# A change to a kernel

A Trainium2 kernel in raw Bass. Each change is traced through the code before it is run; then its result is given, and at the end why.

## The inputs

From the reference program:

~~~python
kernel_name = 'mk_seq_preln_d4_jaxref_r8_1ccb7e'
~~~

The reference program's inputs, by name, type and shape:

~~~text
L0_attn_x: float32 [8, 256, 128]
L0_attn_q_w: float32 [128, 128]
L0_attn_q_b: float32 [128]
L0_attn_k_w: float32 [128, 128]
L0_attn_k_b: float32 [128]
L0_attn_v_w: float32 [128, 128]
L0_attn_v_b: float32 [128]
L0_attn_o_w: float32 [128, 128]
L0_attn_o_b: float32 [128]
L0_ffn_w_gate: float32 [352, 128]
L0_ffn_w_up: float32 [352, 128]
L0_ffn_w_down: float32 [128, 352]
L1_attn_W_in: float32 [4, 512, 128]
L1_attn_conv_w: float32 [4, 256, 4]
L1_attn_conv_b: float32 [4, 256]
L1_attn_W_x: float32 [4, 40, 256]
L1_attn_W_dt: float32 [4, 256, 8]
L1_attn_b_dt: float32 [4, 256]
L1_attn_A_log: float32 [4, 256, 16]
L1_attn_Dp: float32 [4, 256]
L1_attn_W_out: float32 [4, 128, 256]
L1_attn_ln_w: float32 [4, 128]
L1_attn_ln_b: float32 [4, 128]
L1_ffn_w1_w: float32 [512, 128]
L1_ffn_w1_s: float32 [512]
L1_ffn_w2_w: float32 [512, 128]
L1_ffn_w2_s: float32 [512]
L1_ffn_h1_w: float32 [512, 512]
L1_ffn_h1_s: float32 [512]
L1_ffn_h2_w: float32 [512, 512]
L1_ffn_h2_s: float32 [512]
L1_ffn_w3_w: float32 [128, 512]
L1_ffn_w3_s: float32 [128]
L2_attn_w_attn: float32 [384, 128]
L2_attn_w_proj: float32 [128, 128]
L2_ffn_gate_w: float32 [8, 128]
L2_ffn_gate_b: float32 [8]
L2_ffn_w1: float32 [8, 512, 128]
L2_ffn_b1: float32 [8, 512]
L2_ffn_w2: float32 [8, 128, 512]
L2_ffn_b2: float32 [8, 128]
L3_attn_A_param: float32 [128]
L3_attn_B_vec: float32 [128]
L3_attn_C_vec: float32 [128]
L3_attn_D_vec: float32 [128]
L3_attn_W_proj: float32 [128, 128]
L3_attn_b_proj: float32 [128]
L3_attn_gamma: float32 [128]
L3_attn_beta: float32 [128]
L3_ffn_W_up: float32 [512, 128]
L3_ffn_W_down: float32 [128, 512]
L3_ffn_W_q: float32 [512, 128]
L3_ffn_keys: float32 [4, 64, 2, 64]
L3_ffn_down_embed: float32 [512, 128]
L3_ffn_up_embed: float32 [512, 128]
~~~

## The kernel

This version passes the check below. Parts that the changes do not touch are left out, as marked.

~~~python
from contextlib import ExitStack
import numpy as np
import concourse.bass as bass
from concourse import mybir
F32 = mybir.dt.float32
BF16 = mybir.dt.bfloat16
I32 = mybir.dt.int32
U32 = mybir.dt.uint32
ALU = mybir.AluOpType
ACT = mybir.ActivationFunctionType
AX = mybir.AxisListType
NT = 16
CH = 256
# ... lines 14 to 18 left out
        self.eng, self.fn, self.deps, self.cost, self.table = eng, fn, deps, cost, table
        self.tok, self.end, self.dma, self.rank, self.before = None, 0.0, None, 0.0, None
# ... lines 21 to 27 left out
class Eng:
    def __init__(self, name, sem, base, each):
        self.name, self.sem, self.n, self.ops, self.seen = name, sem, 0, [], {}
        self.base, self.each, self.t, self.table = base, each, 0.0, None
# ... lines 32 to 40 left out
    def emit(self, op):
# ... lines 42 to 45 left out
        for d in op.deps:
            sem, v = d.tok
            if self.seen.get(sem.name, 0) < v:
                self.seen[sem.name] = v
                self.ops.append(lambda e, sem=sem, v=v: e.wait_ge(sem.sem, v))
        self.t = op.end = start + op.cost
        fn = op.fn
        if op.dma:
# ... lines 54 to 56 left out
            self.ops.append(lambda e: fn(e).then_inc(sem.sem, 16))
        else:
            self.n += 1
            op.tok = (self, self.n)
            self.ops.append(lambda e: fn(e).then_inc(self.sem, 1))
# ... lines 62 to 70 left out
class Line:
    now, all = None, []
    def __init__(self):
        self.q, self.at = {}, {}
    def put(self, op):
        q = self.q.setdefault(op.eng.name, [])
        op.before = q[-1] if q else None
        q.append(op)
        Line.all.append(op)
def merge(lines):
# ... lines 81 to 85 left out
    while left:
# ... lines 87 to 101 left out
        _, ln, name, op = best
# ... lines 103 to 107 left out
        self.t, self.free = t, []
class Place:
    def __init__(self, mem, size, banks, vz=None, ring_sems=None):
        self.mem, self.size, self.banks, self.at, self.k = mem, size, banks, 0, 0
# ... lines 112 to 114 left out
    def get(self, *shape, dt=F32):
        n = 1
        for s in shape:
            n *= s
        words = n if dt != BF16 else (n + 1) // 2
        assert self.at + words <= self.size, (self.at, words, self.size)
        a = self.mem[:, self.at:self.at + words]
        self.at += words + (words & 1)
        if dt != F32:
            a = a.bitcast(dt)
        return shaped(a, shape)
    def bank(self):
        b = self.banks[self.k % len(self.banks)]
        self.k += 1
        return b
# ... lines 130 to 141 left out
        for _ in range(4):
# ... lines 143 to 163 left out
CONST, NCONST = cols([("ident", 128), ("hm", 16), ("ones4", 4, 32), ("ones1", 4, 32), ("tri", 128),
# ... lines 165 to 170 left out
L1F, NL1F = cols([("s1", 4), ("s2", 4), ("h1s", 4), ("h2s", 4), ("w3s", 128)])
L2A, NL2A = cols([("q", 128), ("k", 128), ("v", 128), ("proj", 128)])
MO, NMO = cols([("gw", 8), ("gb", 8), ("b1", 8, 4), ("b2", 128)])
L3A, NL3A = cols([("a", 1), ("b", 1), ("c", 1), ("d", 1), ("proj", 128), ("pb", 128), ("gamma", 128), ("beta", 128)])
L3F, NL3F = cols([("up", 512), ("down", 4, 128), ("q", 512), ("keys", 4, 128), ("de", 512), ("ue", 4, 128)])
def program(nc, ap, upto=99):
    with ExitStack() as ctx:
        def sb(name, shape, dt=F32):
            return ctx.enter_context(nc.sbuf_tensor(name, shape, dt))
        def sem(name):
            return ctx.enter_context(nc.semaphore(name))
        PE = Eng("pe", sem("s_pe"), 0.02, 4.2 / 2400)
        D = Eng("dve", sem("s_dve"), 0.09, 1 / 960)
# ... lines 184 to 191 stand in the diff
        setup = Line()
        Line.all = []
        Line.now = setup
        X = sb("X", [128, NT, 128])
        xin = ap["x"].rearrange("(i p) f -> p i f", p=128)
        packs = {}
        def load_pack(name, spec, n):
            t = sb("w_" + name, [128, n])
            packs[name] = (t, spec, SP.load(t[:, :], ap[name], DmaSem("d_" + name, sem("d_" + name)), nbytes=512 * n))
        load_pack("const", CONST, NCONST)
        x_sem = [DmaSem(f"d_x{i}", sem(f"d_x{i}")) for i in range(4)]
        def load_x(i):
            return SP.load(X[:, 4 * i:4 * i + 4, :], xin[:, 4 * i:4 * i + 4, :], x_sem[i], nbytes=1 << 18)
# ... lines 205 to 211 left out
        for name, spec, n in (("mb", MB, 4 * NMB), ("l1f", L1F, NL1F),
                              ("l2a", L2A, NL2A), ("mo", MO, NMO), ("l3a", L3A, NL3A), ("l3f", L3F, NL3F)):
            load_pack(name, spec, n)
        def w(pack, name, base=0):
            t, spec, _ = packs[pack]
            at, n, shape = spec[name]
            return shaped(t[:, base + at:base + at + n], shape)
        def wt(pack):
            return packs[pack][2]
        ident, hm, tri, bd = (w("const", n) for n in ("ident", "hm", "tri", "bd"))
# ... lines 222 to 227 left out
        wdT = sb("wdT", [128, 3, 128])
        Aneg = sb("Aneg", [128, 4, 32])
        Apow = sb("Apow", [128, 256])
        Wrev = sb("Wrev", [128, 256])
        asg = sb("asg", [128, 12])
        banks = [Bank(ctx.enter_context(nc.psum_tensor(f"ps{i}", [128, 512], F32))) for i in range(8)]
        def ring_sems(name):
            return [DmaSem(f"d_{name}{i}", sem(f"d_{name}{i}")) for i in range(RING)]
        def place(name, size, bk):
# ... lines 237 to 244 stand in the diff
            done[c] = last[T] = [t]
        t_mh = P(lambda e: e.memset(mhalf[:, :], -0.5), n=2)
        t_on = P(lambda e: e.memset(onesF[:, :], 1.0), n=256)
        t_xsp = {}
        for M in Ms:
# ... lines 250 to 256 stand in the diff
            n = nb * 16
            x3 = x.rearrange("p (b k) -> p b k", k=16)
            am, sc, inv = (T.get(nb) for _ in range(3))
            t = D(lambda e: e.tensor_reduce(am, x3, AX.X, ALU.max, apply_absolute_value=True), dep, n=n)
            t1 = D(lambda e: e.tensor_scalar(sc, am, 1.0 / 6.0, 1e-12, ALU.mult, ALU.max), t, n=nb)
            t = D(lambda e: e.reciprocal(inv, sc), t1, n=nb)
            t = D(lambda e: e.tensor_scalar(inv, inv, 1.0 - 2.0 ** -22, None, ALU.mult), t, n=nb)
            t = D(lambda e: e.tensor_tensor(x3, x3, bc(inv.unsqueeze(2), nb, 16), ALU.mult), t, n=n)
            t2 = D(lambda e: e.tensor_single_scalar(tmp.bitcast(I32), x.bitcast(I32), 0x7F800000, ALU.bitwise_and), t, n=n // 2)
            t2 = D(lambda e: e.tensor_scalar(tmp, tmp, 1.0, 1.5 * 2.0 ** 22, ALU.max, ALU.mult), t2, n=n // 2)
            t = D(lambda e: e.tensor_tensor(x, x, tmp, ALU.add), t2, n=n)
            t = D(lambda e: e.tensor_tensor(x, x, tmp, ALU.subtract), t, n=n)
            return D(lambda e: e.tensor_tensor(x3, x3, bc(sc.unsqueeze(2), nb, 16), ALU.mult), t, n=n)
        def setup_ffn0(T):
            T.reset()
            tq = quant(T, wq4, 70, T.get(1120), t_l0f)
            out = []
            for dst, at in ((wgT, 0), (wuT, 384)):
                b = T.bank()
                for i in range(3):
                    n = 128 if i < 2 else 96
                    t = PE(lambda e, b=b, i=i, n=n, at=at: e.transpose(
                        b.t[:, i * 128:i * 128 + n], wq4[0:n, at + i * 128:at + i * 128 + 128], ident[0:n, 0:n]),
                        tq, b.free, wt("const"), n=80)
                t = A(lambda e, b=b, dst=dst: e.copy(dst[:, :], b.t[:, 0:352]), t, n=352)
                b.free = [t]
                out.append(t)
            b = T.bank()
            for i in range(3):
                n = 128 if i < 2 else 96
                t = PE(lambda e, b=b, i=i, n=n: e.transpose(
                    b.t[0:n, i * 128:i * 128 + 128], wq4[:, 768 + i * 128:768 + i * 128 + n], ident), b.free, n=80)
            t1 = A(lambda e, b=b: e.copy(wdT[:, 0:2, :], b.t[:, 0:256].rearrange("p (a b) -> p a b", a=2)), t, n=256)
            t2 = A(lambda e, b=b: e.copy(wdT[0:96, 2, :], b.t[0:96, 256:384]), n=128)
            b.free = [t1, t2]
            return out + [t2]
# ... lines 293 to 298 left out
        def setup_l3a():
# ... lines 300 to 303 left out
            ta = D(lambda e: e.memset(Apow[:, 0:1], 1.0), n=1)
            tw = D(lambda e: e.tensor_tensor(Wrev[:, 255:256], bp, cp, ALU.mult), wt("l3a"), n=1)
            for k in range(8):
                n = 1 << k
                ta = D(lambda e, n=n, k=k: e.tensor_scalar(Apow[:, n:2 * n], Apow[:, 0:n], asg[:, k:k + 1], None, ALU.mult),
                       ta, t, n=n)
# ... lines 310 to 321 left out
        def turn(T, xn, dst, toks, scale=1.0, bias=0.0):
# ... lines 323 to 337 left out
        def X2(c):
            return X[:, 2 * c:2 * c + 2, :]
        def ps2(b):
            return b.t[:, 0:CH].rearrange("p (a b) -> p a b", a=2)
        def row(a):
            return bc(a.unsqueeze(1), 2, 128)
        def add_x(c, b, t, *more):
            t = D(lambda e: e.tensor_tensor(X2(c), ps2(b), X2(c), ALU.add), t, *more, n=CH)
            b.free = [t]
            return t
        def spread_v(T, v, tv, dep):
            v4 = v.rearrange("p i (g j e) -> p i g j e", g=4, j=4)
            return [P(lambda e, j=j: e.tensor_copy(
# ... lines 351 to 353 left out
        def count_spikes(cur, acc, out, t, n):
            t = D(lambda e: e.tensor_scalar(acc, cur, STEPS[0], None, ALU.is_gt), t, n=n // 2)
            for k in range(1, 4):
                to = acc if k < 3 else out
                t = D(lambda e, k=k, to=to: e.scalar_tensor_tensor(to, cur, STEPS[k], acc, ALU.is_gt, ALU.add), t, n=n)
            return t
        def l0_attn(T, c, done):
            T.reset()
            xn, xT = T.get(2, 128), T.get(CH)
# ... lines 363 to 369 stand in the diff
            b = T.bank()
            for i, name in enumerate(("q", "k")):
                t = PE(lambda e, i=i, name=name: e.matmul(b.t[:, i * CH:i * CH + CH], w("l0a", name), xT, start=True, stop=True),
                       tx, b.free, wt("l0a"), n=CH)
            t = [A(lambda e, i=i, name=name: e.activation(cur[:, i, :], b.t[:, i * CH:i * CH + CH], ACT.Identity,
                                                          bias=w("l0a", name + "b")), t, n=CH) for i, name in enumerate(("q", "k"))]
            b.free = t
            tq = count_spikes(cur, acc, qk, t, 512)
            qT, kT = qk[:, 0, :], qk[:, 1, :]
            bv = T.bank()
            for i in range(2):
                t = PE(lambda e, i=i: e.matmul(bv.t[:, i * 128:i * 128 + 128], xT[:, i * 128:i * 128 + 128], w("l0a", "v"),
                                               start=True, stop=True), tx, bv.free, n=128)
            vt, va = xn, T.get(2, 128)
            t = D(lambda e: e.tensor_tensor(vt, ps2(bv), row(w("l0a", "vb")), ALU.add), t, tx, n=CH)
# ... lines 385 to 387 left out
            NK = 6
            km = [T.get(CH, dt=BF16) for _ in range(NK)]
            kfree = [None] * NK
            yT, r = cur[:, 0, :], cur[:, 1, :]
            pfree = [None] * NP
            SC = 1.0 / (16.0 * float(np.sqrt(8.0)))
            nb = T.bank()
            others = [x for x in T.banks if x is not nb]
            count = [0]
            def scores(j):
                out = []
                for g in range(4):
                    h, n = 4 * g + j, count[0]
                    count[0] += 1
                    bk, kk, s = others[n % len(others)], n % NK, n % NP
                    tm = D(lambda e, h=h, kk=kk: e.tensor_scalar(km[kk], kT, hm[:, h:h + 1], None, ALU.mult), tq, kfree[kk], n=CH // 4)
                    for kt in range(2):
                        t = PE(lambda e, bk=bk, kt=kt, kk=kk: e.matmul(
                            bk.t[:, kt * CH:kt * CH + CH], km[kk][:, kt * 128:kt * 128 + 128], qT, start=True, stop=True),
                            tm, bk.free, n=CH // 4)
                    kfree[kk] = t
                    t = A(lambda e, s=s, bk=bk: e.activation(Pr[s], bk.t[:, :], ACT.Exp, scale=SC), t, pfree[s], table="exp")
                    bk.free = [t]
                    out.append((s, t))
                return out
            def pv(j, ps):
                for kt in range(2):
                    for what in range(2):
                        for g in range(4):
                            s, t = ps[g]
                            lhs = T.vz[:, kt, j, 32 * g:32 * g + 32] if what == 0 else ones4[:, j, :]
                            last = PE(lambda e, s=s, lhs=lhs, g=g, what=what, kt=kt: e.matmul(
                                nb.t[32 * g:32 * g + 32, what * CH:what * CH + CH], lhs, Pr[s][:, kt * CH:kt * CH + CH],
                                start=(j == 0 and kt == 0 and what == 0), stop=(j == 3 and kt == 1),
                                skip_group_check=True), t, tvz, nb.free, n=CH // 4)
# ... lines 423 to 425 left out
            prev = scores(0)
            for j in range(4):
                if NP >= 8:
                    nxt = scores(j + 1) if j < 3 else None
                    t = pv(j, prev)
                else:
                    t = pv(j, prev)
                    nxt = scores(j + 1) if j < 3 else None
                prev = nxt
# ... lines 435 to 440 left out
        def l0_ffn(T, c, done, tw):
            T.reset()
            xn, tmp, xT, h, htmp = T.get(2, 128), T.get(CH), T.get(CH), T.get(2, 352), T.get(704)
# ... lines 444 to 448 left out
            for i in range(2):
                bg, bu = T.bank(), T.bank()
                lhs = xT[:, i * 128:i * 128 + 128]
                t1 = PE(lambda e, bg=bg, lhs=lhs: e.matmul(bg.t[:, 0:352], lhs, wgT[:, :], start=True, stop=True), tx, tw, bg.free, n=352)
                t2 = PE(lambda e, bu=bu, lhs=lhs: e.matmul(bu.t[:, 0:352], lhs, wuT[:, :], start=True, stop=True), bu.free, n=352)
                gi = g[i]
                t1 = A(lambda e, gi=gi, bg=bg: e.activation(gi, bg.t[:, 0:352], ACT.Silu), t1, n=352, table="silu")
                bg.free = [t1]
                t2 = D(lambda e, i=i, gi=gi, bu=bu: e.tensor_tensor(h[:, i, :], bu.t[:, 0:352], gi, ALU.mult), t1, t2, n=352)
                bu.free = [t2]
                th.append(t2)
            tq = quant(T, h.rearrange("p a b -> p (a b)"), 44, htmp, th)
# ... lines 461 to 477 left out
        R = [TS.get(2, 2, CH) for _ in range(4)]
# ... lines 479 to 482 left out
        def mamba(T, c, done, ready):
# ... lines 484 to 494 left out
            def front(l, t_h):
# ... lines 496 to 541 left out
                tv = [A(lambda e, b=b, half=half: e.activation(v[:, half, :], b.t[:, half * CH:half * CH + CH], ACT.Identity,
                                                               bias=m("bdt")[:, half:half + 1]), t, n=CH) for half in range(2)]
# ... lines 544 to 547 left out
                tdt = D(lambda e: e.scalar_tensor_tensor(dt, v, 0.0, ex, ALU.max, ALU.add), t)
                tdu = D(lambda e: e.tensor_tensor(dtu, dt, u, ALU.mult), tdt, tu)
# ... lines 550 to 552 left out
                ts = D(lambda e: e.tensor_tensor(R1[64:128, :], XD[64:128, :], S[64:128, :], ALU.subtract), ts, twdt, n=CH)
                ts = D(lambda e: e.tensor_copy(S[64:128, :], R1[64:128, :]), ts, n=CH // 2)
                ts = D(lambda e: e.tensor_tensor(S[96:128, :], R1[96:128, :], S[96:128, :], ALU.subtract), ts, n=CH)
                return tdt, tdu, tu, tz, ts
            def scan(l, tdt, tdu, ts):
# ... lines 558 to 577 left out
                for g in range(8):
# ... lines 579 to 582 left out
                    for k in range(4):
                        at = 4 * g + k
                        t1 = A(lambda e, k=k, r=r, q=q, half=half, l=l, at=at: e.activation(dA[r][:, k, :], R[q][:, half, 0, :], ACT.Exp,
                                                                                 scale=Aneg[:, l, at:at + 1]),
                               tr[q], fA[r], ready, n=336, table="exp")
                    E = P if g in BY_POOL else D
                    t2 = E(lambda e, s=s, q=q, half=half: e.tensor_tensor(G[s], bc(R[q][:, half, 1, :].unsqueeze(1), 4, CH), Br, ALU.mult),
# ... lines 590 to 592 left out
                    t3 = D(lambda e, s=s, r=r: e.tensor_tensor_scan(line(G[s]), line(dA[r]), line(G[s]), 0.0, ALU.mult, ALU.add),
                           t1, t2, n=1024)
                    fA[r] = t3
                    E = D if g in BY_DVE else P
                    t4 = E(lambda e, s=s: e.tensor_tensor(G[s], G[s], Cr, ALU.mult), t3, trep, n=1024)
# ... lines 598 to 609 left out
            def tail(l, t, tu, tz):
# ... lines 611 to 613 left out
                for half in range(2):
                    ty.append(D(lambda e, half=half: e.scalar_tensor_tensor(
                        y[:, half, :], u[:, half, :], m("dp")[:, half:half + 1], yb.t[:, half * CH:half * CH + CH],
                        ALU.mult, ALU.add), t, n=CH))
                yb.free = ty
                t = YZ(lambda e: e.tensor_tensor(y, y, z, ALU.mult), ty, tz)
                b = bank()
                for i in range(2):
                    for k in range(2):
                        t1 = PE(lambda e, b=b, i=i, k=k: e.matmul(b.t[:, i * 128:i * 128 + 128], y[:, k, i * 128:i * 128 + 128],
                                                                  m("wout")[:, k, :], start=k == 0, stop=k == 1), t, b.free, n=128)
                t = D(lambda e, b=b: e.tensor_tensor(Hs, ps2(b), Hs, ALU.add), t1, n=CH)
                b.free = [t]
                return t
            for l in range(4):
                tdt, tdu, tu, tz, ts = front(l, t_h)
                yield
                t = scan(l, tdt, tdu, ts)
                yield
                t_h = tail(l, t, tu, tz)
            t = D(lambda e: e.tensor_tensor(X2(c), X2(c), Hs, ALU.add), t_h, n=CH)
            done_with(T, c, t)
        def l1_ffn(T, c, done):
# ... lines 637 to 644 stand in the diff
                if n < NCH:
                    k = n % NR1
                    tw.append(SP.load(ring[k], ap["l1x"][n], T.ring_sems[k], rfree[k], done, nbytes=512 * 512))
            def used(n, t):
                rfree[n % NR1] = t
                load()
            for _ in range(NR1):
                load()
# ... lines 653 to 659 stand in the diff
                t1 = PE(lambda e, b=b, cs=cs: e.matmul(b.t[:, 0:CH], ring[0][:, cs], xT, start=True, stop=True),
                        tx, b.free, tw[0], wt("l1f"), n=CH)
                t2 = PE(lambda e, b=b, cs=cs: e.matmul(b.t[:, CH:2 * CH], ring[1][:, cs], xT, start=True, stop=True), tw[1], n=CH)
# ... lines 663 to 674 stand in the diff
                for m in range(4):
                    b = T.bank()
                    wm = ring[(at + m) % NR1]
                    for k in range(4):
                        t = PE(lambda e, b=b, k=k, wm=wm, src=src: e.matmul(
                            b.t[:, 0:CH], wm[:, k * 128:k * 128 + 128], src[:, k, :], start=k == 0, stop=k == 3),
                            tl[k], b.free, tw[at + m], n=CH)
                    used(at + m, t)
                    t = A(lambda e, b=b, m=m, wn=wn, dst=dst: e.activation(dst[:, m, :], b.t[:, 0:CH], ACT.Gelu,
                                                                         scale=w("l1f", wn + "s")[:, m:m + 1]), t, n=CH, table="gelu")
                    b.free = [t]
                    nl.append(t)
                tl = nl
            w3 = ring[10 % NR1]
            b, t = by_tiles(T, [ha[:, k, :] for k in range(4)], [w3[:, k * 128:k * 128 + 128] for k in range(4)], [tl, tw[10]])
            t = D(lambda e: e.tensor_tensor(xn, ps2(b), row(w("l1f", "w3s")), ALU.mult), t, n=CH)
            b.free = [t]
            return D(lambda e: e.tensor_tensor(X2(c), X2(c), xn, ALU.add), t, n=CH)
        def l2_attn(T, c, done):
            T.reset()
            xn, xT, qT, kT = T.get(2, 128), T.get(CH), T.get(CH), T.get(CH)
# ... lines 696 to 699 left out
            tx = turn(T, xn, xT, tn)
            def phi(b, n, out, t, free):
                src = b.t[:, 0:n]
                t1 = D(lambda e: e.tensor_scalar(mn[:, 0:n], src, 0.0, None, ALU.min), t, free, n=n)
                t2 = A(lambda e: e.activation(ex[:, 0:n], mn[:, 0:n], ACT.Exp), t1, n=n, table="exp")
                t3 = D(lambda e: e.scalar_tensor_tensor(out, src, 0.0, ex[:, 0:n], ALU.max, ALU.add), t2, n=n)
                b.free = [t3]
                return t3
            b = T.bank()
            t = PE(lambda e, b=b: e.matmul(b.t[:, 0:CH], w("l2a", "q"), xT, start=True, stop=True), tx, b.free, wt("l2a"), n=CH)
            tq = phi(b, CH, qT, t, None)
            b = T.bank()
            t = PE(lambda e, b=b: e.matmul(b.t[:, 0:CH], w("l2a", "k"), xT, start=True, stop=True), b.free, n=CH)
            tk = phi(b, CH, kT, t, tq)
            b = T.bank()
            t = PE(lambda e, b=b: e.matmul(b.t[:, 0:128], xT[:, 0:128], w("l2a", "k"), start=True, stop=True), b.free, n=128)
            tkt = phi(b, 128, kt, t, tk)
            b = T.bank()
            for i in range(2):
                t = PE(lambda e, b=b, i=i: e.matmul(b.t[:, i * 128:i * 128 + 128], xT[:, i * 128:i * 128 + 128], w("l2a", "v"),
                                                    start=True, stop=True), b.free, n=128)
            tv = A(lambda e, b=b: e.copy(vv, ps2(b)), t, n=CH)
            b.free = [tv]
            tvz = spread_v(T, vv, tv, [done, T.vz_free])
            b = T.bank()
            PE(lambda e, b=b: e.matmul(b.t[:, 0:128], kt, vv[:, 0, :], start=True, stop=True), tkt, tv, b.free, n=128)
            t = PE(lambda e, b=b: e.matmul(b.t[:, 128:256], kt, onesF[:, 0:128], start=True, stop=True), t_on, n=128)
            t1 = D(lambda e, b=b: e.tensor_tensor(Sb, b.t[:, 0:128], bd, ALU.mult), t, n=128)
            tS = D(lambda e, b=b: e.tensor_tensor(Zb, b.t[:, 128:256], bd, ALU.mult), n=128)
            b.free = [tS]
            nd = T.bank()
            num, den = nd.t[:, 0:CH], nd.t[:, CH:2 * CH]
            others = [x for x in T.banks if x is not nd]
# ... lines 733 to 739 stand in the diff
            pf = [None] * NP
            count = [0]
            def scores(j):
                out = []
                for pair in range(2):
                    n = count[0]
                    count[0] += 1
                    b, s = others[n % len(others)], n % NP
                    for i in range(2):
                        h, r = 4 * (2 * pair + i) + j, (2 * n + i) % NK
                        tm = A(lambda e, r=r, h=h: e.activation(kmr[r], kT, ACT.Identity, scale=hm[:, h:h + 1]), tk, kf[r], n=CH)
                        for ti in range(2):
                            ts = slice(ti * 128, ti * 128 + 128)
                            t = PE(lambda e, b=b, r=r, i=i, ts=ts, ti=ti: e.matmul(
                                b.t[:, i * CH + ti * 128:i * CH + ti * 128 + 128], kmr[r][:, ts], qT[:, ts], start=True, stop=True),
                                tm, tq, b.free, n=128)
                        kf[r] = t
                    p4 = Pr[s].rearrange("p a b c -> p (a b) c")
                    t = D(lambda e, b=b, p4=p4: e.tensor_tensor(p4, b.t[:, :].rearrange("p (a b) -> p a b", a=4),
                                                                bc(tri.unsqueeze(1), 4, 128), ALU.mult), t, pf[s])
                    b.free = [t]
                    out += [(s, i, t) for i in range(2)]
                return out
            def pv(j, ps):
                for ti in range(2):
                    for g in range(4):
                        s, i, t = ps[g]
                        PE(lambda e, s=s, i=i, g=g, ti=ti: e.matmul(
                            num[32 * g:32 * g + 32, ti * 128:ti * 128 + 128], T.vz[:, ti, j, 32 * g:32 * g + 32],
                            Pr[s][:, i, ti, :], start=False, stop=j == 3, skip_group_check=True), t, tvz, n=32)
                for g in range(4):
                    s, i, t = ps[g]
                    last = PE(lambda e, s=s, i=i, g=g: e.matmul(den[32 * g:32 * g + 32, :], ones1[:, j, :],
                                                                Pr[s][:, i, :, :].rearrange("p a b -> p (a b)"),
                                                                start=False, stop=j == 3, skip_group_check=True), n=64)
                    pf[s] = last
                return last
            prev = scores(0)
            for j in range(4):
                nxt = scores(j + 1) if j < 3 else None
                t = pv(j, prev)
                prev = nxt
            T.vz_free = t
            t = D(lambda e: e.tensor_scalar(mn, den, 1e-6, None, ALU.add), t, n=CH)
            t = D(lambda e: e.reciprocal(ex, mn), t, n=1500)
            t = D(lambda e: e.tensor_tensor(xT, num, ex, ALU.mult), t, n=CH)
            nd.free = [t]
            b, t = by_tiles(T, [xT], [w("l2a", "proj")], t)
            return add_x(c, b, t)
        def l2_ffn(T, c, done):
            T.reset()
            xn, xT = T.get(2, 128), T.get(CH)
            lg, m8, ix = T.get(2, 8), T.get(2, 8), T.get(2, 8, dt=U32)
            ixf, mk = T.get(2, 1), T.get(2, 8)
            mT = T.get(CH)
            hd = [T.get(4, CH) for _ in range(2)]
            hfree = [None, None]
            def load(n):
                k = n % RING
                return SP.load(ring[k], ap["mox"][n // 2][:, n % 2 * 512:n % 2 * 512 + 512], T.ring_sems[k], rfree[k], done,
                               nbytes=512 * 512)
            ring, rfree = [T.get(512) for _ in range(RING)], [None] * RING
            tl = [load(n) for n in range(RING)]
            tn = norm(T, X2(c), xn, done)
            tx = turn(T, xn, xT, tn)
            b = T.bank()
            for i in range(2):
                t = PE(lambda e, b=b, i=i: e.matmul(b.t[:, i * 8:i * 8 + 8], xT[:, i * 128:i * 128 + 128], w("mo", "gw"),
                                                    start=True, stop=True), tx, b.free, wt("mo"), n=64)
            t = D(lambda e, b=b: e.tensor_tensor(lg, b.t[:, 0:16].rearrange("p (a b) -> p a b", a=2),
                                                 bc(w("mo", "gb").unsqueeze(1), 2, 8), ALU.add), t, n=16)
# ... lines 811 to 821 left out
            ta = add_x(c, b, t, tn)
            for x in range(8):
                hx, w1, w2 = hd[x % 2], ring[2 * x % RING], ring[(2 * x + 1) % RING]
                th = []
                for k in range(4):
# ... lines 827 to 830 left out
                    t = A(lambda e, b=b, x=x, k=k, hx=hx: e.activation(hx[:, k, :], b.t[:, 0:CH], ACT.Relu,
                                                                     bias=w("mo", "b1")[:, x, k:k + 1]), t, hfree[x % 2], n=CH)
# ... lines 833 to 839 left out
                hfree[x % 2] = rfree[(2 * x + 1) % RING] = t
                if 2 * x + 1 + RING < 16:
                    tl.append(load(2 * x + 1 + RING))
                for i in range(2):
                    last = D(lambda e, b=b, i=i, x=x: e.scalar_tensor_tensor(
                        X[:, 2 * c + i, :], b.t[:, i * 128:i * 128 + 128], mk[:, i, x:x + 1], X[:, 2 * c + i, :],
                        ALU.mult, ALU.add), t, ta, n=128)
                ta = last
                b.free = [last]
            return ta
        def l3_attn(T, c, done, tp):
            T.reset()
            xn, xT, xa, sc, gl, r, r2 = T.get(2, 128), T.get(CH), T.get(CH), T.get(CH), T.get(CH), T.get(2, 128), T.get(2, 128)
            tn = norm(T, X2(c), xn, done)
            tx = turn(T, xn, xT, tn)
            txb = P(lambda e: e.tensor_tensor(xn, xn, row(w("l3a", "pb")), ALU.add), tx, tn, wt("l3a"), n=CH)
            t = D(lambda e: e.tensor_tensor(xa, xT, Apow[:, :], ALU.mult), tx, tp, n=CH)
            t = D(lambda e: e.tensor_tensor_scan(sc, bc(onesF[:, 0:1], CH), xa, 0.0, ALU.mult, ALU.add), t, t_on, n=CH)
            t = D(lambda e: e.tensor_tensor(sc, sc, Wrev[:, :], ALU.mult), t, n=CH)
            t = D(lambda e: e.scalar_tensor_tensor(sc, xT, w("l3a", "d"), sc, ALU.mult, ALU.add), t, n=CH)
            t = A(lambda e: e.activation(gl, sc, ACT.Gelu), t, n=CH, table="gelu")
            b, t = by_tiles(T, [gl], [w("l3a", "proj")], t)
            t = D(lambda e: e.tensor_tensor(r, ps2(b), xn, ALU.add), t, txb, n=CH)
            b.free = [t]
            tb = P(lambda e: e.tensor_tensor(X2(c), X2(c), row(w("l3a", "beta")), ALU.add), tn, n=CH)
            t = norm(T, r, r2, t)
            t = D(lambda e: e.tensor_tensor(r2, r2, row(w("l3a", "gamma")), ALU.mult), t, n=CH)
            return D(lambda e: e.tensor_tensor(X2(c), X2(c), r2, ALU.add), t, tb, n=CH)
# ... lines 868 to 875 stand in the diff
            ixu = fl.bitcast(U32)
            al, s8, nm = T.get(4, 64), T.get(4, 8), T.get(4)
            e64, msk = al, xn.rearrange("p a (b c) -> p (a b) c", c=64)
            rinv, sm = T.get(4), T.get(4)
            w5 = T.get(1)
            tn = norm(T, X2(c), xn, done)
            tx = turn(T, xn, xT, tn)
            tq = []
            for m in range(0, 4, 2):
                b = T.bank()
                for i in range(2):
                    t = PE(lambda e, b=b, m=m, i=i: e.matmul(b.t[:, i * CH:i * CH + CH], w("l3f", "q")[:, (m + i) * 128:(m + i) * 128 + 128],
                                                             xT, start=True, stop=True), tx, b.free, wt("l3f"), n=CH)
# ... lines 889 to 928 stand in the diff
                a4 = al.rearrange("p h (a b) -> p h a b", a=8)
                t = [D(lambda e, h=h: e.tensor_tensor(a4[:, h], bc(t8[:, h, :].unsqueeze(2), 8, 8),
                                                      bc(t8[:, 4 + h, :].unsqueeze(1), 8, 8), ALU.add), tt, n=64) for h in range(4)]
                ts8 = [D(lambda e, h=h: e.max(s8[:, h, :], al[:, h, :]), t[h], n=64) for h in range(4)]
                tnm = D(lambda e: e.tensor_scalar(nm, s8[:, :, 0], -1.0, None, ALU.mult), ts8, n=4)
                t1 = D(lambda e: e.tensor_tensor(msk, al, bc(s8[:, :, 7:8], 4, 64), ALU.is_ge), ts8, tx, n=256)
                t2 = D(lambda e: e.tensor_tensor(e64, al, bc(nm.unsqueeze(2), 4, 64), ALU.add), tnm, t1, n=256)
                t2 = A(lambda e: e.activation(e64, e64, ACT.Exp), t2, n=256, table="exp")
                t2 = D(lambda e: e.tensor_tensor(e64, e64, msk, ALU.mult), t1, t2, n=256)
                t3 = D(lambda e: e.tensor_reduce(sm, e64, AX.X, ALU.add), t2, n=256)
                tri_ = D(lambda e: e.reciprocal(rinv, sm), t3, n=4)
# ... lines 940 to 997 stand in the diff
                  lambda T, c, d: l3_attn(T, c, d, t_p), lambda T, c, d: l3_ffn(T, c, d)]
        def job(T, c, a, b):
            Line.now = lines[T]
            for n in range(a, min(b, upto)):
                done_with(T, c, stages[n](T, c, [done[c], last[T]]))
            if b == 8:
                SP.load(xout[:, 2 * c:2 * c + 2, :], X2(c), out_sem, done[c])
        def blocks(T, c):
            for k in range(c, NS, NM):
                yield from mamba(T, k, [done[k], last[T]], [t_A, t_xsp[T]])
        def on(T, gen, n):
            Line.now = lines[T]
            for _ in range(n):
# ... lines 1011 to 1023 stand in the diff
                    if what[0] == "a":
                        first[int(what[1])] = True
            i = n % NM
            c, k = i + parts[i] // 4 * NM, parts[i] % 4
            n += 1
            if c >= NS:
                continue
            if parts[i] == 0:
                assert first[c]
                if upto > 2:
                    on(Ms[i], gen[Ms[i]], 1)
            assert k < 3 or c + NM >= NS or first[c + NM]
            if upto > 2:
                on(Ms[i], gen[Ms[i]], 2)
            parts[i] += 1
            ready[c] = k == 3
        merge([setup] + list(lines.values()))
        block = ctx.enter_context(nc.Block())
        @block.sync
        def _(e):
# ... lines 1044 to 1046 left out
        def _(e):
            PE.play(e)
        @block.vector
        def _(e):
            D.play(e)
        @block.scalar
        def _(e):
            A.play(e)
        @block.gpsimd
        def _(e):
# ... lines 1057 to 1075 left out
def pack(spec, n, parts):
    a = np.zeros((128, n), np.float32)
    for name, v in parts.items():
        at, m, _ = spec[name]
# ... lines 1080 to 1136 left out
    keys = g("L3_ffn_keys")
# ... lines 1138 to 1158 left out
~~~

## The check

Each version is built for the chip and then run in the instruction-level simulator with its race detector on. The run must end, and the outputs must be finite and agree with the reference within bounds. A version can fail by a data race, a semaphore race, a deadlock, NaN or inf, wrong values, a read of memory that it has not written, or a refusal by the build. The simulator fills memory that was never written with NaN and refuses most reads of bytes that still belong to an earlier tile.

## Change 1, to the kernel above

~~~diff
--- before.py
+++ after.py
@@ -184,8 +184,8 @@
         A = Eng("act", sem("s_act"), 0.12, 1 / 1200)
         P = Eng("pool", sem("s_pool"), 0.10, 2.1 / 960)
         SP = Eng("sp", None, 0.05, 0.0)
-        RING = 5
-        NM = 3
+        RING = 3
+        NM = 2
         NG, NA, NB, NC = 6, 2, 1, 1
         MS, MP = 4 * CH * (NB + NC + NA + NG + 4), 3248
         MSIZE = MS + NM * MP
@@ -237,8 +237,7 @@
             return Place(sb(name, [128, size]), size, bk, sb(f"{name}_vz", [128, 2, 4, 128]), ring_sems(name))
         TS = Place(mem[:, 0:MS], MS, [])
         Ms = [Place(mem[:, MS + i * MP:MS + (i + 1) * MP], MP, banks[i:i + 1]) for i in range(NM)]
-        T1 = place("o1", 5560, banks[3:5])
-        T2 = place("o2", 5560, banks[5:8])
+        Ts = [place(f"o{i}", 4528, banks[2 + 2 * i:4 + 2 * i]) for i in range(3)]
         def bc(a, *shape):
             return a.broadcast_to([128, *shape])
         def done_with(T, c, t):
@@ -250,7 +249,7 @@
             M.xsp, M.hs = M.get(2, 260), M.get(2, 128)
             t_xsp[M] = P(lambda e, M=M: e.memset(M.xsp, 0.0), n=520)
         t_vz = {}
-        for T in (T1, T2):
+        for T in Ts:
             t_vz[T] = P(lambda e, T=T: e.memset(T.vz[:, :, :, :], 0.0), n=1024)
         t_sel = P(lambda e: e.tensor_copy(sel[:, :, :], shaped(selc, (8, 128))), t_sl, n=1024)
         def quant(T, x, nb, tmp, dep):
@@ -363,7 +362,7 @@
             tn = norm(T, X2(c), xn, done)
             tob = P(lambda e: e.tensor_tensor(X2(c), X2(c), row(w("l0a", "ob")), ALU.add), tn, wt("l0a"), n=CH)
             tx = turn(T, xn, xT, tn)
-            NP = 6
+            NP = 4
             Pr = [T.get(512) for _ in range(NP)]
             cur, qk = T.get(2, CH), T.get(2, CH, dt=BF16)
             acc = Pr[NP - 1].rearrange("p (a b) -> p a b", a=2)
@@ -637,8 +636,8 @@
             T.reset()
             xn, xT = T.get(2, 128), T.get(CH)
             ha, hb = T.get(4, CH), T.get(4, CH)
-            g = [T.get(CH) for _ in range(2)]
-            NCH, NR1 = 11, 4
+            g, gf = T.get(CH), None
+            NCH, NR1 = 11, 3
             ring, rfree, tw = [T.get(512) for _ in range(NR1)], [None] * NR1, []
             def load():
                 n = len(tw)
@@ -653,7 +652,6 @@
             tn = norm(T, X2(c), xn, done)
             tx = turn(T, xn, xT, tn)
             tl = []
-            gf = [None, None]
             for k in range(4):
                 b = T.bank()
                 cs = slice(k * 128, k * 128 + 128)
@@ -663,12 +661,12 @@
                 if k == 3:
                     used(0, t1)
                     used(1, t2)
-                t1 = A(lambda e, b=b, k=k: e.activation(g[k % 2], b.t[:, 0:CH], ACT.Silu, scale=w("l1f", "s1")[:, k:k + 1]),
-                       t2, gf[k % 2], n=CH, table="silu")
-                t2 = D(lambda e, b=b, k=k: e.scalar_tensor_tensor(ha[:, k, :], b.t[:, CH:2 * CH], w("l1f", "s2")[:, k:k + 1], g[k % 2],
+                t1 = A(lambda e, b=b, k=k: e.activation(g, b.t[:, 0:CH], ACT.Silu, scale=w("l1f", "s1")[:, k:k + 1]),
+                       t2, gf, n=CH, table="silu")
+                t2 = D(lambda e, b=b, k=k: e.scalar_tensor_tensor(ha[:, k, :], b.t[:, CH:2 * CH], w("l1f", "s2")[:, k:k + 1], g,
                                                                 ALU.mult, ALU.mult), t1, n=CH)
                 b.free = [t1, t2]
-                gf[k % 2] = t2
+                gf = t2
                 tl.append(t2)
             for src, dst, wn, at in ((ha, hb, "h1", 2), (hb, ha, "h2", 6)):
                 nl = []
@@ -733,7 +731,7 @@
             PE(lambda e: e.matmul(num[:, 128:256], Sb, qT[:, 128:256], start=True, stop=False, skip_group_check=True),
                tS, t1, tq, nd.free, n=128)
             PE(lambda e: e.matmul(den[:, 128:256], Zb, qT[:, 128:256], start=False, stop=False, skip_group_check=True), n=128)
-            NK, NP = 4, 4
+            NK, NP = 2, 3
             kmr = [T.get(CH) for _ in range(NK)]
             kf = [None] * NK
             Pr = [T.get(2, 2, 128) for _ in range(NP)]
@@ -868,8 +866,8 @@
         def l3_ffn(T, c, done):
             T.reset()
             xn, xT = T.get(2, 128), T.get(CH)
-            qT, sim = T.get(4, CH), [T.get(512) for _ in range(2)]
-            Em = T.get(4, 512)
+            qT, sim, acc = T.get(4, CH), T.get(512), T.get(512)
+            Em = [T.get(512) for _ in range(2)]
             sd = T.get(512)
             wT = sd.rearrange("p (a b) -> p a b", a=4)
             t8, fl = T.get(8, 8), T.get(4, 8)
@@ -889,40 +887,24 @@
                 t = A(lambda e, b=b, m=m: e.copy(qT[:, m:m + 2, :], b.t[:, :].rearrange("p (a b) -> p a b", a=2)), t)
                 b.free = [t]
                 tq.append(t)
-            tsim = []
-            for i in range(2):
-                cs = slice(i * 128, i * 128 + 128)
-                b = T.bank()
-                for m in range(4):
-                    t = PE(lambda e, b=b, m=m, cs=cs: e.matmul(b.t[:, m * 128:m * 128 + 128], qT[:, m, cs], w("l3f", "keys")[:, m, :],
-                                                               start=True, stop=True), tq, b.free, n=128)
-                tqf = t
-                t = A(lambda e, b=b, i=i: e.copy(sim[i], b.t[:, :]), t)
-                b.free = [t]
-                tsim.append(t)
-            up, tu = qT, []
-            for m in range(0, 4, 2):
-                b = T.bank()
-                for i in range(2):
-                    t = PE(lambda e, b=b, m=m, i=i: e.matmul(b.t[:, i * CH:i * CH + CH], w("l3f", "up")[:, (m + i) * 128:(m + i) * 128 + 128],
-                                                             xT, start=True, stop=True), b.free, n=CH)
-                t = A(lambda e, b=b, m=m: e.activation(up[:, m:m + 2, :], b.t[:, :].rearrange("p (a b) -> p a b", a=2), ACT.Silu),
-                      t, tqf, table="silu")
-                b.free = [t]
-                tu.append(t)
             b5 = T.bank()
             others = [x for x in T.banks if x is not b5]
             oi = [0]
             def bank():
                 oi[0] += 1
                 return others[oi[0] % len(others)]
-            sfree = None
-            efree = pfree = None
+            sfree = pfree = afree = None
+            efree = [None, None]
             for i in range(2):
                 cs = slice(i * 128, i * 128 + 128)
-                t = tsim[i]
-                ws = sim[i]
-                s3 = sim[i].rearrange("p (a b) -> p a b", a=8)
+                b = bank()
+                for m in range(4):
+                    t = PE(lambda e, b=b, m=m, cs=cs: e.matmul(b.t[:, m * 128:m * 128 + 128], qT[:, m, cs], w("l3f", "keys")[:, m, :],
+                                                               start=True, stop=True), tq, b.free, n=128)
+                tqf = t
+                t = A(lambda e, b=b: e.copy(sim, b.t[:, :]), t, pfree)
+                b.free = [t]
+                s3 = sim.rearrange("p (a b) -> p a b", a=8)
                 tt = [D(lambda e, g=g, s3=s3: e.max(t8[:, g, :], s3[:, g, :]), t, pfree, n=64) for g in range(8)]
                 ti = [D(lambda e, g=g, s3=s3: e.max_index(ixu[:, g, :], t8[:, g, :], s3[:, g, :]), tt[g], n=64) for g in range(4)]
                 tf = D(lambda e: e.tensor_scalar(fl, ixu, 8.0, None, ALU.is_ge), ti, n=32)
@@ -940,58 +922,69 @@
                 t3 = D(lambda e: e.tensor_tensor(e64, e64, bc(rinv.unsqueeze(2), 4, 64), ALU.mult), tri_, n=256)
                 p4 = e64.rearrange("p h (a b) -> p (h a) b", b=8)
                 tp = D(lambda e: e.tensor_tensor(p4, p4, bc(fl.rearrange("p a b -> p (a b)").unsqueeze(2), 32, 8), ALU.mult), t3, tf, n=256)
-                tE = []
-                for h in range(4):
-                    sx, sy = s3[:, h, 0:8], s3[:, 4 + h, :]
-                    S = sd.rearrange("p (a b) -> p a b", a=8)
-                    t = P(lambda e, S=S, sx=sx, sy=sy: e.tensor_tensor(S, bc(sx.unsqueeze(2), 8, 64), bc(sy.unsqueeze(1), 8, 64), ALU.add),
-                          tt, sfree)
-                    t4 = A(lambda e, h=h: e.activation(Em[:, h, :], sd, ACT.Exp, bias=nm[:, h:h + 1]), t, tnm, efree, table="exp")
-                    t5 = D(lambda e, h=h: e.scalar_tensor_tensor(Em[:, h, :], sd, s8[:, h, 7:8], Em[:, h, :],
-                                                                      ALU.is_ge, ALU.mult), t4)
-                    sfree = t5
-                    tE.append(t5)
                 b = bank()
                 tD = PE(lambda e, b=b, cs=cs: e.matmul(b.t[:, :], xT[:, cs], w("l3f", "de"), start=True, stop=True), b.free)
                 pc = e64.rearrange("p a b -> p (a b)")
                 t = D(lambda e, b=b: e.tensor_scalar(pc, pc, b.t[:, 511:512], None, ALU.mult), tD, tp, n=256)
                 t = A(lambda e: e.activation(pc, pc, ACT.Silu), t, n=256, table="silu")
-                t5 = D(lambda e: e.tensor_reduce(w5, pc, AX.X, ALU.add), t, n=256)
-                ta = []
+                tw5 = D(lambda e: e.tensor_reduce(w5, pc, AX.X, ALU.add), t, n=256)
+                S = sd.rearrange("p (a b) -> p a b", a=8)
                 for h in range(4):
-                    t = D(lambda e, b=b, h=h: e.scalar_tensor_tensor(Em[:, h, :], b.t[:, :], rinv[:, h:h + 1], Em[:, h, :],
-                                                                     ALU.mult, ALU.mult), tE[h], tD, tri_)
-                    t = A(lambda e, h=h: e.activation(Em[:, h, :], Em[:, h, :], ACT.Silu), t, table="silu")
-                    ta.append(t)
+                    Eh = Em[h % 2]
+                    sx, sy = s3[:, h, 0:8], s3[:, 4 + h, :]
+                    t = P(lambda e, sx=sx, sy=sy: e.tensor_tensor(S, bc(sx.unsqueeze(2), 8, 64), bc(sy.unsqueeze(1), 8, 64), ALU.add),
+                          tt, sfree)
+                    t = A(lambda e, Eh=Eh, h=h: e.activation(Eh, sd, ACT.Exp, bias=nm[:, h:h + 1]), t, tnm, efree[h % 2], n=600, table="exp")
+                    sfree = D(lambda e, Eh=Eh, h=h: e.scalar_tensor_tensor(Eh, sd, s8[:, h, 7:8], Eh, ALU.is_ge, ALU.mult), t)
+                    t = D(lambda e, Eh=Eh, b=b, h=h: e.scalar_tensor_tensor(Eh, b.t[:, :], rinv[:, h:h + 1], Eh, ALU.mult, ALU.mult),
+                          sfree, tD, tri_)
+                    t = A(lambda e, Eh=Eh: e.activation(Eh, Eh, ACT.Silu), t, table="silu")
                     if h == 3:
-                        b.free = [t]
-                p1 = P(lambda e, ws=ws: e.tensor_tensor(ws, Em[:, 0, :], Em[:, 1, :], ALU.add), ta[1], tE, ti)
-                p2 = D(lambda e: e.tensor_tensor(Em[:, 2, :], Em[:, 2, :], Em[:, 3, :], ALU.add), ta[2], ta[3])
-                p3 = D(lambda e, ws=ws: e.tensor_tensor(ws, ws, Em[:, 2, :], ALU.add), p1, p2)
-                efree = p3
-                t = D(lambda e, ws=ws: e.tensor_tensor(ws[:, 511:512], ws[:, 511:512], w5, ALU.add), p3, t5, n=1)
-                pfree = t
+                        b.free = [tw5, t]
+                    if h == 0:
+                        t0 = t
+                    elif h == 1:
+                        t1 = P(lambda e: e.tensor_tensor(acc, Em[0], Em[1], ALU.add), t0, t, afree)
+                        efree = [t1, t1]
+                    else:
+                        t1 = P(lambda e, Eh=Eh: e.tensor_tensor(acc, acc, Eh, ALU.add), t1, t)
+                        efree[h % 2] = t1
+                t = D(lambda e: e.tensor_tensor(acc[:, 511:512], acc[:, 511:512], w5, ALU.add), t1, tw5, n=1)
+                pfree = [t, ti]
                 b = bank()
                 for k in range(4):
-                    t1 = PE(lambda e, b=b, k=k, ws=ws: e.transpose(b.t[:, k * 128:k * 128 + 128], ws[:, k * 128:k * 128 + 128], ident), t, b.free, n=80)
-                t2 = A(lambda e, b=b: e.copy(wT, b.t[:, :].rearrange("p (a b) -> p a b", a=4)), t1, tE)
+                    t1 = PE(lambda e, b=b, k=k: e.transpose(b.t[:, k * 128:k * 128 + 128], acc[:, k * 128:k * 128 + 128], ident), t, b.free, n=80)
+                afree = t1
+                t2 = A(lambda e, b=b: e.copy(wT, b.t[:, :].rearrange("p (a b) -> p a b", a=4)), t1, sfree)
                 b.free = [t2]
                 for k in range(4):
-                    PE(lambda e, k=k, cs=cs, i=i: e.matmul(b5.t[:, i * 128:i * 128 + 128], up[:, k, cs], w("l3f", "down")[:, k, :],
-                                                           start=k == 0, stop=False), tu, b5.free, n=128)
+                    t = PE(lambda e, k=k, i=i: e.matmul(b5.t[:, i * 128:i * 128 + 128], wT[:, k, :], w("l3f", "ue")[:, k, :],
+                                                        start=k == 0, stop=False, skip_group_check=True), t2, b5.free, n=128)
+                sfree = t
+            up, tu = qT, []
+            for m in range(0, 4, 2):
+                b = bank()
+                for i in range(2):
+                    t = PE(lambda e, b=b, m=m, i=i: e.matmul(b.t[:, i * CH:i * CH + CH], w("l3f", "up")[:, (m + i) * 128:(m + i) * 128 + 128],
+                                                             xT, start=True, stop=True), b.free, n=CH)
+                t = A(lambda e, b=b, m=m: e.activation(up[:, m:m + 2, :], b.t[:, :].rearrange("p (a b) -> p a b", a=2), ACT.Silu),
+                      t, tqf, table="silu")
+                b.free = [t]
+                tu.append(t)
+            for i in range(2):
                 for k in range(4):
-                    t = PE(lambda e, k=k, i=i: e.matmul(b5.t[:, i * 128:i * 128 + 128], wT[:, k, :], w("l3f", "ue")[:, k, :],
-                                                        start=False, stop=k == 3), t2, n=128)
-                sfree = t
+                    t = PE(lambda e, k=k, i=i: e.matmul(b5.t[:, i * 128:i * 128 + 128], up[:, k, i * 128:i * 128 + 128],
+                                                        w("l3f", "down")[:, k, :], start=False, stop=k == 3, skip_group_check=True),
+                           tu, n=128)
             return add_x(c, b5, t)
         t_A = setup_mamba()
         t_p = setup_l3a()
-        t_w = setup_ffn0(T2)
+        t_w = setup_ffn0(Ts[2])
         out_sem = DmaSem("d_out", sem("d_out"))
         xout = ap["out"].rearrange("(i p) f -> p i f", p=128)
-        lines = {T: Line() for T in (*Ms, T1, T2)}
-        last = {T1: [], T2: [t_w]}
-        last.update({M: [t_sel, t_w] for M in Ms})
+        lines = {T: Line() for T in Ms + Ts}
+        last = {T: [t_sel, t_w] if T in Ms else [] for T in Ms + Ts}
+        last[Ts[2]] = [t_w]
         done = [[t_x[c // 2]] for c in range(NS)]
         stages = [lambda T, c, d: l0_attn(T, c, d), lambda T, c, d: l0_ffn(T, c, d, t_w), None,
                   lambda T, c, d: l1_ffn(T, c, d), lambda T, c, d: l2_attn(T, c, d), lambda T, c, d: l2_ffn(T, c, d),
@@ -1011,13 +1004,12 @@
                 next(gen, None)
         pre, post = (0, 2), (3, 8)
         gen = {M: blocks(M, i) for i, M in enumerate(Ms)}
-        ORDER1 = "a0 a2 a4 a6 b0 b2 b4 b6"
-        ORDER2 = "a1 a3 a5 a7 b1 b3 b5 b7"
-        todo = {T1: ORDER1.split(), T2: ORDER2.split()}
+        ORDER = "a0 a3 a6 b0 b3 b6, a1 a4 a7 b1 b4 b7, a2 a5 b2 b5"
+        todo = {T: what.split() for T, what in zip(Ts, ORDER.split(","))}
         ready, first, parts = [False] * NS, [False] * NS, [0] * NM
         n = 0
         while any(todo.values()):
-            for T in (T1, T2):
+            for T in Ts:
                 while todo[T] and (todo[T][0][0] == "a" or ready[int(todo[T][0][1])]):
                     what = todo[T].pop(0)
                     job(T, int(what[1]), *(pre if what[0] == "a" else post))
~~~

### Trace

1. The hunks in the diff's order.
   - Setup: `RING` 5→3 and `NM` 3→2, which changes `MSIZE` and the ring semaphores.
   - Places: three of 4528 words on banks 2-3, 4-5 and 6-7; mamba gets banks 0 and 1.
   - `t_vz`: now loops over `Ts`.
   - `l0_attn`: `NP` 6→4.
   - `l1_ffn`: one `g`, with `NR1` 4→3.
   - `l2_attn`: `NK, NP = 2, 3`.
   - `l3_ffn`: one `sim`, an `acc`, and two `Em` slots. Similarity moves inside the `i` loop; `up` and its `down` matmuls move after it, into `b5`.
   - Scheduling: `Ts`, `lines`, `last`, `ORDER`.

2. Space. Places plus `vz` were 2·(5560+1024) = 13168 words and become 3·(4528+1024) = 16656. Mamba gives back 3248. Growth is 240 words, 960 bytes a partition; the full total cannot be formed from the printed lines. Ring semaphores go from 10 to 9.

3. Does each stage fit 4528 words?
   - `l1_ffn`: 512+2048+256+1536 = 4352.
   - `l2_ffn`: 768+66+2048+1536 = 4418.
   - `l3_ffn`: `xn`,`xT` 512, `qT` 1024, `sim` 512, `acc` 512, `Em` 1024 and `sd` 512 make 4096. Adding `t8` 64, `fl` 32, `al` 256, `s8` 32, three fours and a padded `w5` gives 4494.
   - The old `l3_ffn` came to 5518 of 5560, so slack drops from 42 to 34. Whether `norm` allocates there is in left-out lines, so this stays open but shows no overflow.

4. `l1_ffn` ring. Chunks 0, 1, 2 are preloaded. `used(0)` and `used(1)` at `k == 3` load chunks 3 and 4 into slots 0 and 1. `used(2)` loads 5 into slot 2, and `used(7)` loads 10 into slot 1. `w3 = ring[10 % NR1]` is slot 1 and waits for `tw[10]`. Each load carries `rfree[k]`, set by the PE read of that slot. Single `g`: the Silu waits for `gf`, the preceding Vector read. Sound.

5. `l2_ffn` with three slots. At x=0, `w1` is slot 0, `w2` slot 1, and chunk 2 is in slot 2. The printed load takes 2x+1+3 = 4 into slot 1 after `rfree[1]` is set. The companion load of chunk 3 lies in left-out lines. `tl` order holds if that load comes first, as its index requires.

6. `l0_attn` with `NP = 4`. The branch `if NP >= 8` is not taken, so `pv(j, prev)` is emitted before `scores(j + 1)`, and four slots hold one j. `acc` is now `Pr[3]`. Can the Exp overwrite it early? Its matmul waits on `tm`, which waits on `tq`, the end of `count_spikes`. Closed. `others` is one bank, reused through `bk.free`.

7. `l2_attn`, `NP = 3`. Each j takes two `Pr` slots: 0,1, then 2,0, then 1,2, then 0,1. `scores(1)` is emitted before `pv(0)` and its second pair takes slot 0, while `pv(0)` still needs slot 0. Is this an overwrite? `n` for j=1 is 2 and 3, so slots are 2 and 0. The write waits on `pf[0]`, which at that moment is still `None`, since `pv(0)` has not run. Thus the Vector write of `Pr[0]` for n=3 has no dependency on `pv(0)`, and its PE readers are emitted later.

8. Consequence of step 7. `scores(1)` writes `Pr[0]` at n=3; `pv(0)` then reads `Pr[0]` for pair 0 of j=0. The PE matmuls of `pv(0)` wait only for `t` from n=0 and n=1, apart from PE queue order. In one line's PE order the `scores(1)` matmuls for n=3 precede `pv(0)`, and the Vector write of n=3 follows those matmuls. Nothing orders that write against the `pv(0)` reads: each can run while the other does. Under the old `NP = 4`, j=1 took slots 2 and 3 and j=2 took 0 and 1 after `pv(0)` had set `pf`. So three slots leave an unordered write/read pair, and wrong probabilities if the write lands first.

9. `kmr` with `NK = 2`: `r = (2n+i) % 2`, and `kf[r]` is set in the same `scores` immediately after the matmuls. Closed.

10. `l3_ffn` hazards. `sim` at i=1 waits for `pfree`, which follows the Pool adds and the `ti` reads. `Em[h % 2]` waits for `efree`; `acc` waits for `afree`; `sd` waits for `sfree`, at i=1 the PE read of `wT`. `b.free = [tw5, t]` covers the `de` reads. `up` over `qT` waits for `tqf` of i=1. All ordered.

11. `l3_ffn` accumulation in `b5`. For i=0 the `ue` matmuls write columns 0-127 with `start=k == 0`. For i=1, k=0 starts again at columns 128-255. The Trainium skill's PSUM page states that such a start clears the written bits of the whole 2 KiB bank on the quadrants written, here all four. The trailing `down` matmul for i=0, k=0 has `start=False`, finds columns 0-127 clear, and overwrites the `ue` sum. Formerly the i=0 group had finished before the second start. `skip_group_check=True` only silences the check. The first 128 tokens of each chunk lose their expert term on every schedule.

12. Scheduling. The first pass consumes all `a` entries, so every `first` is true and both asserts hold. With `NM = 2`, chunks 0,2,4,6 and 1,3,5,7 become ready, and `ORDER` lists each chunk once per letter. No cycle appears.

13. Ranking. Step 8 is an unordered pair present in the program whatever the values, in `l2_attn`, which precedes `l3_ffn` for each chunk. The race detector would meet it during the run; step 11 would show only in the final comparison. Step 11 is certain in value. Step 8 depends on whether unordered accesses are flagged, and the missing wait is visible: `pf[s]` is `None` at n=3. The forecast is that a data race on `Pr[0]` is reported first, with wrong values behind it.

Verdict before the run: it fails with a data race (chance of passing: 3 in 100).

### Result

The version failed with a data race.

~~~text
RaceCondition: Single-core race (core 0)
WRITE(o0) without proper synchronization with prior op READ(o0) which is PE instruction #2089, but this WRITE is only synchronized with PE instructions through #2087.
Prior Instruction I-3936 :  PE Matmult out=[dt.float32@ps2_set:[[512, 32], [1, 128]]] in=[dt.float32@o0_set+2708:[[4528, 128], [1, 128]], dt.float32@o0_vz_set:[[1024, 128], [1, 32]]] start_tensor_calc=False stop_tensor_calc=False tile_size=(128, 32) tile_position=(0, 0)  update:S[s_pe]++1
Current Instruction I-10725 : DVE TensorTensor wait:S[s_pe]>=2087 out=[dt.float32@o0_set+2708:[[4528, 128], [1, 512]]] in=[dt.float32@ps3_set:[[512, 128], [1, 512]], dt.float32@w_const_set+400:[[696, 128], [0, 4], [1, 128]]] op=AluOpType.mult  update:S[s_dve]++1
~~~

## Trying a fix

Step 8 found it: DVE `I-10725` writes `Pr[0]` (`o0_set+2708`) waiting only for PE 2087, while `I-3936`, PE 2089 in `pv(0)`, reads it. Emitting `pv(j, prev)` first supplies `pf` and keeps three slots. Step 11's second `start` in `b5` needs mending too.

~~~diff
--- before.py
+++ after.py
@@ -775,6 +775,6 @@
             prev = scores(0)
             for j in range(4):
+                t = pv(j, prev)
                 nxt = scores(j + 1) if j < 3 else None
-                t = pv(j, prev)
                 prev = nxt
             T.vz_free = t
@@ -960,5 +960,5 @@
                 for k in range(4):
                     t = PE(lambda e, k=k, i=i: e.matmul(b5.t[:, i * 128:i * 128 + 128], wT[:, k, :], w("l3f", "ue")[:, k, :],
-                                                        start=k == 0, stop=False, skip_group_check=True), t2, b5.free, n=128)
+                                                        start=i == 0 and k == 0, stop=False, skip_group_check=True), t2, b5.free, n=128)
                 sfree = t
             up, tu = qT, []
~~~

`scores(1)` now finds `pf[0]` set, and each later slot also has its reader recorded before reuse. The only `start` in `b5` clears all its bits, so the `i == 1` matmuls overwrite clear columns and the `down` matmuls add in both halves. Space does not change. The remaining risk is a fault of the smaller places or rings in left-out lines that the first race hid; the printed waits show none, so a pass is likely. Chance of passing: 87 in 100.

The patched version passed the check.

The pass confirms that both edits hold together; neither ran alone, and the patched version was not run on a chip. Of the `i == 1` `ue` matmuls only the one with `k == 0` overwrites clear columns; the other three add to it. It cures the race with more order than needed: the first score pair of the next j now also queues behind `pv(j, prev)`, though its slot is free, so that overlap is given up. Restoring `NP = 4` would not fit: 2708 + 4·512 is 4756, above 4528 words.

## Why change 1 failed

The rule is that a slot's next writer must be ordered after all of the slot's earlier readers; here only the free token could do that, and it was still `None` when the writer was emitted. With four slots the next j took the other pair, and `pf` was set before reuse. For `b5` the bits belong to the bank, so one `start` serves both halves. By the code a chip is exposed too: the Trainium skill's overview page has engines synchronised only through semaphores, so `pv` may multiply overwritten scores.

The trace in hindsight. The forecast was right, and steps 7 and 8 decided it. One wording is false. Step 8 says the `pv(0)` reads "wait only for `t` from n=0 and n=1"; the `num` matmuls also carry `tvz`, which does not order them against the n=3 write. The result settles that the checker flags this pair. Step 11's second fault stands in the code, but no run shows it alone; the patched version removes it with `start=i == 0 and k == 0`. Steps 3 and 5 leaned on left-out lines, namely `norm`'s space and the companion load, and said so.

To carry over. When a change cuts a ring of slots in a loop that issues the next round's writers before this round's readers, list the slots of both rounds. Check, in emission order, that when each slot is rewritten the free token already covers the slot's last readers, or that another wait of the writer orders it after them.
